# A change to a kernel

A Trainium2 kernel in Tile. Each change is traced through the code before it is run; then its result is given, and at the end why.

## The inputs

From the reference program:

~~~python
kernel_name = 'mk_decoder_preln_d1_seqx_r8_217c9c'
~~~

The reference program's inputs, by name, type and shape:

~~~text
x: float32 [64, 128, 128]
ctx_1024: float32 [64, 77, 128]
mask_BxSxS2_if1: int32 [64, 128, 77]
L0_attn_Wq: float32 [128, 128]
L0_attn_Wk: float32 [128, 128]
L0_attn_Wv: float32 [128, 128]
L0_attn_Wff: float32 [128, 128]
L0_attn_bff: float32 [128]
L0_xattn_Wq: float32 [128, 128]
L0_xattn_bq: float32 [128]
L0_xattn_Wk: float32 [128, 128]
L0_xattn_bk: float32 [128]
L0_xattn_Wv: float32 [128, 128]
L0_xattn_bv: float32 [128]
L0_xattn_Wo: float32 [128, 128]
L0_xattn_bo: float32 [128]
L0_ffn_Wp: float32 [128, 128]
L0_ffn_sim_matrix: float32 [8, 128]
L0_ffn_temperature: float32 []
L0_ffn_W1: float32 [8, 128, 512]
L0_ffn_b1: float32 [8, 512]
L0_ffn_W2: float32 [8, 512, 128]
L0_ffn_b2: float32 [8, 128]
~~~

## The kernel

This version passes the check below. Parts that the changes do not touch are left out, as marked.

~~~python
from contextlib import ExitStack, nullcontext
import concourse.bass as bass
import concourse.tile as tile
from concourse import mybir
from concourse.masks import make_identity
from concourse._compat import with_exitstack
F32 = mybir.dt.float32
I32 = mybir.dt.int32
BF16 = mybir.dt.bfloat16
AF = mybir.ActivationFunctionType
ALU = mybir.AluOpType
AX = mybir.AxisListType
P = 128
H = 16
DH = 8
HG = 4
NG = H // HG
GB = 4
EPS = 1e-5
# ... lines 20 to 26 stand in the diff
    ctx: ExitStack,
    tc: tile.TileContext,
    x: bass.AP,
    ctxT: bass.AP,
    mask: bass.AP,
    wqT: bass.AP, wkT: bass.AP, wvT: bass.AP, wffT: bass.AP, bff: bass.AP,
    cqT: bass.AP, bq: bass.AP, ckT: bass.AP, bk: bass.AP,
    cvT: bass.AP, bv: bass.AP, coT: bass.AP, bo: bass.AP,
    wp: bass.AP, wpT: bass.AP, sim: bass.AP, temperature: bass.AP,
    w1: bass.AP,
    b1: bass.AP,
    w2: bass.AP,
    b2: bass.AP,
    out: bass.AP,
):
    nc = tc.nc
    B, S, D = x.shape
    S2 = ctxT.shape[2]
    E, _, F = w1.shape
    NFC = F // P
    NGRP = B // GB
    T = GB * S
    const = ctx.enter_context(tc.tile_pool(name="const", bufs=1))
    xs = [const.tile([P, GB, D], F32, tag=f"xs{g}", name=f"xs{g}") for g in range(NGRP)]
    def load_x(g):
        if g < NGRP:
            nc.sync.dma_start(xs[g], x[g * GB : (g + 1) * GB].rearrange("b t d -> t b d"))
    def load(src, shape, name):
        t = const.tile(shape, F32, tag=name, name=name)
        nc.scalar.dma_start(t, src)
        return t
    load_x(0)
    wq_s, wk_s, wv_s = (
        load(w, [P, D], n) for w, n in ((wqT, "wq_s"), (wkT, "wk_s"), (wvT, "wv_s"))
    )
    bff_s = load(bff.partition_broadcast(P), [P, D], "bff_s")
    for g in range(1, 4):
        load_x(g)
    W = {}
    wpg = const.tile([P, D + E], F32, tag="wpg", name="wpg")
    def load_rest():
        for w, n in (
            (wffT, "wff_s"), (cqT, "cq_s"), (ckT, "ck_s"), (cvT, "cv_s"), (coT, "co_s"),
            (wp, "wp_s"),
        ):
            W[n] = load(w, [P, D], n)
        W["bq_s"] = load(bq.rearrange("(p o) -> p o", o=1), [P, 1], "bq_s")
        W["bk_s"] = load(bk.rearrange("(p o) -> p o", o=1), [P, 1], "bk_s")
        W["bv_s"] = load(bv.rearrange("(p o) -> p o", o=1), [P, 1], "bv_s")
        W["bo_s"] = load(bo.partition_broadcast(P), [P, D], "bo_s")
        W["sim_s"] = load(sim, [E, D], "sim_s")
        W["tmp_s"] = load(temperature.partition_broadcast(E), [E, 1], "tmp_s")
        nc.scalar.dma_start(wpg[:, 0:D], wpT)
    def finish_weights():
        nc.vector.tensor_scalar(W["bq_s"], W["bq_s"], float(DH) ** -0.5, None, ALU.mult)
        t = work.tile([P, P], F32, tag="bvb", name="bvb", bufs=1)
        nc.vector.tensor_copy(t, W["bv_s"].to_broadcast([P, P]))
        pb = ps_m.tile([P, D], F32, tag="mm", name="pb")
        nc.tensor.matmul(pb, t, W["co_s"], start=True, stop=True)
        nc.vector.tensor_tensor(W["bo_s"], pb, W["bo_s"], ALU.add)
# ... lines 87 to 104 stand in the diff
    make_identity(nc, ident)
    ioi = const.tile([P, E], I32, tag="ioi", name="ioi")
    nc.gpsimd.iota(ioi, pattern=[[1, E]], base=-E, channel_multiplier=0)
    iom = const.tile([P, E], F32, tag="iom", name="iom")
    nc.gpsimd.tensor_copy(iom, ioi)
    ident_b = const.tile([P, P], BF16, tag="ident_b", name="ident_b")
    nc.vector.tensor_copy(ident_b, ident)
    ones_f = const.tile([P, P], F32, tag="ones_f", name="ones_f")
    nc.gpsimd.memset(ones_f, 1.0)
    tri = const.tile([P, P], F32, tag="tri", name="tri")
    nc.gpsimd.affine_select(
        out=tri, in_=ones_f, compare_op=ALU.is_ge, fill=0.0, base=-1,
        pattern=[[1, P]], channel_multiplier=-1,
    )
    low = const.tile([P, E, E], F32, tag="low", name="low")
    nc.gpsimd.affine_select(
        out=low, in_=ones_f[:, : E * E].rearrange("p (e f) -> p e f", f=E),
        compare_op=ALU.is_ge, fill=0.0, base=0, pattern=[[1, E], [-1, E]], channel_multiplier=0,
    )
    MAXT = B * S // TILE
    tid = const.tile([P, 64], F32, tag="tid", name="tid")
    tii = const.tile([P, 64], I32, tag="tii", name="tii")
    nc.gpsimd.iota(tii, pattern=[[1, 64]], base=0, channel_multiplier=0)
    nc.gpsimd.tensor_copy(tid, tii)
    stat = const.tile([P, B, 2], F32, tag="stat", name="stat")
    rstd = const.tile([P, B], F32, tag="rstd", name="rstd")
    shift = const.tile([P, B], F32, tag="shift", name="shift")
    work = ctx.enter_context(tc.tile_pool(name="work", bufs=2))
    def stats(i):
        g, b = divmod(i, GB)
        st = work.tile([P, nc.vector.BN_STATS_DIM], F32, tag="st", name="st", bufs=4)
        nc.vector.bn_stats(st, xs[g][:, b, :])
        nc.vector.bn_aggr(stat[:, i, :], st)
    def inverse_root(r, v):
        t = work.tile([P, GB], F32, tag="newton", name="newton")[: v.shape[0], : v.shape[1]]
        nc.gpsimd.tensor_tensor(r, v, half_s[: v.shape[0], : v.shape[1]], ALU.pow)
# ... lines 141 to 163 stand in the diff
        )
    def transposed(psum, src, dst):
        tp = psum.tile([P, GB, P], F32, tag="mm", name="tp")
        for b in range(GB):
            nc.tensor.transpose(tp[:, b, :], src[:, b, :], ident)
        nc.scalar.copy(dst, tp.rearrange("p b t -> p (b t)"))
    ps_m = ctx.enter_context(tc.tile_pool(name="ps_m", bufs=2, space=bass.MemoryType.PSUM))
    hp = ctx.enter_context(tc.tile_pool(name="hp", bufs=1))
    big = ctx.enter_context(tc.tile_pool(name="big", bufs=1, space=bass.MemoryType.DRAM))
    prob = const.tile([P, B, 2], F32, tag="prob", name="prob")
    slot = const.tile([P, B, 2], I32, tag="slot", name="slot")
    slot_f = const.tile([P, B, 2], F32, tag="slot_f", name="slot_f")
    back = const.tile([P, B, 2], I32, tag="back", name="back")
    zero = const.tile([P, 1, D], F32, tag="zero", name="zero")
    nc.vector.memset(zero, 0.0)
    zero_s = zero.to_broadcast([P, TILE // P, D])
    class Part:
        def __init__(self, n, first, last):
            self.n, self.first, self.last = n, first, last
# ... lines 183 to 190 left out
            self.base = const.tile([P, E], F32, tag=f"base{n}", name=f"base{n}")
# ... lines 192 to 194 left out
        def spare(self, n):
            at = E * self.step + n * TILE
            nc.sync.dma_start(
                self.x[at : at + TILE, :].rearrange("(h p) d -> p h d", p=P), zero_s
            )
    parts = [Part(0, 0, SPLIT), Part(1, SPLIT, NGRP)]
    def gate_weights():
# ... lines 202 to 208 left out
        nc.gpsimd.tensor_tensor(rn, rn, sn, ALU.mult)
        nc.gpsimd.tensor_scalar(sq, W["sim_s"], rn, None, ALU.mult)
        pt = ps_m.tile([P, E], F32, tag="mm", name="pt")
        nc.tensor.transpose(pt, sq, ident[:E, :E])
        snT = work.tile([P, E], F32, tag="snT", name="snT", bufs=1)
        nc.vector.tensor_copy(snT, pt)
        pg = ps_m.tile([P, E], F32, tag="mm", name="pg")
        nc.tensor.matmul(pg, W["wp_s"], snT, start=True, stop=True)
        nc.vector.tensor_copy(wpg[:, D:], pg)
    def route(g):
        part = parts[g >= SPLIT]
        v = {}
        at = slice(g * GB, (g + 1) * GB)
        full = [P, GB, E]
        def over_e(t):
# ... lines 224 to 231 stand in the diff
        def project(h):
            if h == 0:
                v["ssq"], v["raw"] = tiny("ssq", (P, GB)), tiny("raw")
            pp = ps_m.tile([P, 2, D + E], F32, tag="mm", name="pp")
            for k in range(2):
                b = 2 * h + k
                nc.tensor.matmul(
                    pp[:, k, :], v["xT"][:, b * S : (b + 1) * S], wpg, start=True, stop=True
                )
            nc.vector.tensor_copy(v["raw"][:, 2 * h : 2 * h + 2, :], pp[:, :, D:])
            for k in range(2):
                b = 2 * h + k
                nc.scalar.activation(
                    pp[:, k, 0:D], pp[:, k, 0:D], AF.Square, accum_out=v["ssq"][:, b : b + 1]
                )
            if h == 1:
                nc.gpsimd.tensor_scalar(v["ssq"], v["ssq"], 1e-24, None, ALU.max)
                v["rn"] = tiny("rnorm", (P, GB))
                inverse_root(v["rn"], v["ssq"])
        ioe = iom.unsqueeze(1).to_broadcast(full)
        def largest(n):
            if n == 0:
                v["gate"] = tiny("gate")
                nc.vector.tensor_tensor(v["gate"], v["raw"], over_e(v["rn"]), ALU.mult)
                left = v["gate"]
            else:
                left = tiny("rest")
                nc.vector.scalar_tensor_tensor(
                    left.rearrange("p b e -> p (b e)"),
                    v["h", 0].rearrange("p b e -> p (b e)"), -3.0e38,
                    v["gate"].rearrange("p b e -> p (b e)"), ALU.mult, ALU.add,
                )
            m = v["v", n] = tiny(f"v{n}", (P, GB))
            nc.vector.tensor_reduce(m, left, AX.X, ALU.max)
            h = v["h", n] = tiny(f"h{n}")
            nc.vector.tensor_tensor(h, left, over_e(m), ALU.is_equal)
            nc.vector.tensor_tensor(h, h, ioe, ALU.mult)
            first = tiny(f"first{n}", (P, GB))
            nc.vector.tensor_reduce(first, h, AX.X, ALU.min)
            nc.vector.tensor_tensor(h, over_e(first), ioe, ALU.is_equal)
        def count():
# ... lines 273 to 290 left out
        def place():
            pr = ps_m.tile([P, GB * E], F32, tag="mm", name="pr")
# ... lines 293 to 298 left out
            row = tiny("row")
# ... lines 300 to 307 left out
            nc.vector.tensor_tensor(prob[:, at, 1], v["e"], p0, ALU.mult)
            for k in range(2):
                at_k = tiny(f"at{k}")
                nc.vector.tensor_tensor(at_k, row, v["h", k], ALU.mult)
                f = tiny(f"f{k}", (P, GB))
                nc.vector.tensor_reduce(f, at_k, AX.X, ALU.add)
                nc.vector.tensor_copy(slot_f[:, at, k], f)
                nc.vector.tensor_copy(slot[:, at, k], f)
            sending.extend(
                lambda behind, b=b, k=k: scatter(b, k, behind)
                for b in range(GB) for k in range(2)
            )
        def scatter(b, k, behind):
            i = nc.gpsimd.indirect_dma_start(
                out=part.x,
                out_offset=bass.IndirectOffsetOnAxis(ap=slot[:, g * GB + b, k : k + 1], axis=0),
                in_=v["xn"][:, b, :], in_offset=None,
            )
# ... lines 326 to 411 stand in the diff
    def apart(inst, group):
        tc.declare_no_dep(inst, group=group, reason="rows of their own")
        tc.add_to_no_dep_group(group, inst)
    def attention():
        jobs = [(cross, g) for cross in (False, True) for g in range(NGRP)]
        NB = len(jobs) * GB
        with (
            tc.tile_pool(name="heads", bufs=1) as heads,
            tc.tile_pool(name="grp", bufs=2) as grp,
            tc.tile_pool(name="unit", bufs=8) as unit,
            tc.tile_pool(name="rows", bufs=3, space=bass.MemoryType.DRAM) as dram,
            tc.tile_pool(name="ps_s", bufs=3, space=bass.MemoryType.PSUM) as ps_s,
            tc.tile_pool(name="ps_t", bufs=2, space=bass.MemoryType.PSUM) as ps_t,
            tc.tile_pool(name="ps_o", bufs=1, space=bass.MemoryType.PSUM) as ps_o,
        ):
            vms = [
                heads.tile([P, GB * NG, HG, 32], F32, tag=f"vm{n}", name=f"vm{n}")
                for n in range(3)
            ]
            last = heads.tile([P, NG], F32, tag="last", name="last")
            nc.gpsimd.memset(last, 1.0)
            for sign in (1, -1):
                nc.gpsimd.affine_select(
                    out=last, in_=last, compare_op=ALU.is_ge, fill=0.0, base=-31 * sign,
# ... lines 436 to 442 stand in the diff
                    for n in range(3)
# ... lines 444 to 455 stand in the diff
                if n >= len(jobs) or not jobs[n][0]:
                    return
                g = jobs[n][1]
                c = grp.tile([P, GB, S2], F32, tag="ctx", name="ctx")
                nc.sync.dma_start(c, ctxT[:, g * GB : (g + 1) * GB, :])
                m = grp.tile([P, GB, S2], I32, tag="mask", name="mask", bufs=1)
                nc.sync.dma_start(m, mask[g * GB : (g + 1) * GB].rearrange("b t k -> t b k"))
                G[n]["ctx"], G[n]["mask"] = c, m
            def prologue(n):
                cross, g = jobs[n]
                v = G[n]
                K = S2 if cross else S
                wq_, wk_, wv_ = (
# ... lines 469 to 477 stand in the diff
                        nc.gpsimd.tensor_scalar(
                            v["bias"], v["mask"], 0.0, NEG, ALU.is_equal, ALU.mult
                        )
                def trans():
                    v["xnT"] = grp.tile([P, T], F32, tag="xnT", name="xnT", bufs=1)
                    transposed(ps_m, v["xn"], v["xnT"])
                def spread(t, K, heads):
                    d = dram.tile([P, GB * K], F32, tag=f"d{K}", name="d")
# ... lines 486 to 492 stand in the diff
                            src[c],
                        )
                def query():
                    pq = ps_m.tile([P, T], F32, tag="mm", name="pq")
                    nc.tensor.matmul(pq, wq_, v["xnT"], start=True, stop=True)
                    qT = grp.tile([P, T], F32, tag="qT", name="qT", bufs=1)
                    if cross:
                        nc.scalar.activation(qT, pq, AF.Identity, bias=W["bq_s"], scale=scale)
                    else:
                        nc.scalar.activation(qT, pq, AF.Copy, scale=scale)
                    v["qh"] = qhs[n % 3]
                    spread(qT, S, v["qh"])
                def key():
                    src = v["ctx"].rearrange("p b k -> p (b k)") if cross else v["xnT"]
                    pk = ps_m.tile([P, GB * K], F32, tag="mm", name="pk")
                    nc.tensor.matmul(pk, wk_, src, start=True, stop=True)
                    kT = grp.tile([P, T], F32, tag="kT", name="kT", bufs=1)[:, : GB * K]
                    if cross:
                        nc.scalar.activation(kT, pk, AF.Identity, bias=W["bk_s"])
                    else:
                        nc.scalar.copy(kT, pk)
                    spread(kT, K, khs[n % 3])
                    v["kh"] = khs[n % 3].rearrange("p r b t -> p r (b t)")[:, :, 0 : GB * K]
                    v["kh"] = v["kh"].rearrange("p r (b t) -> p r b t", t=K)
                def value():
                    pv = ps_m.tile([P, GB, D], F32, tag="mm", name="pv")
                    for b in range(GB):
                        src = v["ctx"][:, b, :] if cross else v["xnT"][:, b * S : (b + 1) * S]
                        nc.tensor.matmul(pv[:K, b, :], src, wv_, start=True, stop=True)
                    v["v"] = vms[n % 3]
# ... lines 523 to 529 stand in the diff
                    if a is not None:
                        n, b = divmod(a, GB)
                        v = G[n]
                        K = S2 if jobs[n][0] else S
                        ps = ps_s.tile([P, HG, K], F32, tag="s", name="ps")
                        v["ps", b, x] = ps
                        rows = slice(32 * x, 32 * x + 31)
                        tiles.append((v, b, rows, ps, "qh", "kh"))
                    if t is not None:
                        n, b = divmod(t, GB)
                        v = G[n]
                        K = S2 if jobs[n][0] else S
                        pt = ps_t.tile([P, HG, S], F32, tag="t", name="pt")
                        v["pt", b, y] = pt
                        rows = slice(32 * y, 32 * y + 32)
                        tiles.append((v, b, rows, pt[:K], "kh", "qh"))
                for r in range(HG):
                    for v, b, rows, pt, still, moving in tiles:
# ... lines 548 to 551 left out
                for v, b, rows, pt, still, moving in tiles:
                    if "bias" in v:
                        one = (v["bias"][:, b, :], ident_b)
                        left, right = one if still == "kh" else one[::-1]
                        K = right.shape[-1]
# ... lines 557 to 569 left out
            def turn(n, p):
                v = G[n]
                m = v.pop(("m", p)).rearrange("p c r b -> p (c r b)")
                R = NG * HG * 2
                pm = ps_m.tile([P, P], F32, tag="mm", name="pm")
                nc.tensor.transpose(pm[:R], m, ident)
                mt = unit.tile([P, P], F32, tag="mt", name="mt", bufs=2)
                nc.scalar.copy(mt[:R], pm[:R])
                md = dram.tile([R, P], F32, tag="md", name="md")
                nc.scalar.dma_start(md, mt[:R])
                nc.sync.dma_start(
                    v["qh"][31::32, :, 2 * p : 2 * p + 2, :].rearrange("p r b q -> p r (b q)"),
                    md.rearrange("(c r b) q -> c r (b q)", c=NG, b=2),
                )
            def exps(i, c):
                n, b = divmod(i, GB)
# ... lines 586 to 592 stand in the diff
            def values(i):
                n, b = divmod(i, GB)
                v = G[n]
                K = S2 if jobs[n][0] else S
                if b % 2 == 0:
                    v["o"] = ps_o.tile([P, 2, S // 32, 2, 32], F32, tag="o", name="po")
                for j in range(HG):
                    first = j % 2 == 0
                    for c in range(NG):
                        w = v["v"][:K, b * NG + c].rearrange("p j w -> p (j w)")
                        at = 32 * j if first else 32 * j - 16
                        nc.tensor.matmul(
                            v["o"][32 * c : 32 * c + 32, b % 2, :, j // 2, :],
                            w[:, at : at + 32],
                            v["e", b, c][:K, j, :].rearrange("p (n q) -> p n q", q=32),
                            start=first, stop=not first,
                        )
                if b % 2:
                    n8 = 2 * S // 32
                    t1 = grp.tile([P, n8, HG, 16], F32, tag="t1", name="t1")
                    nc.vector.transpose(
                        t1.rearrange("p n j w -> p (n j w)"),
                        v["o"].rearrange("p b n r w -> p (b n r w)"),
                    )
                    t2 = grp.tile([P, n8, HG, DH], F32, tag="t2", name="t2")
                    def divide():
                        r = grp.tile([P, n8, HG], F32, tag="r", name="r")
                        nc.vector.reciprocal(r, t1[:, :, :, DH])
                        nc.vector.tensor_tensor(
                            t2, t1[:, :, :, 0:DH],
                            r.unsqueeze(3).to_broadcast([P, n8, HG, DH]), ALU.mult,
                        )
                    def back():
                        v["aT", b // 2] = grp.tile([P, 2, S], F32, tag="aT", name="aT")
                        nc.vector.transpose(
                            v["aT", b // 2].rearrange("p b q -> p (b q)"),
                            t2.rearrange("p n j d -> p (n j d)"),
                        )
                    soon.extend((divide, back))
            def project(n, p):
                cross, g = jobs[n]
                v = G[n]
                wo_ = W["co_s" if cross else "wff_s"]
                py = ps_m.tile([P, 2, D], F32, tag="mm", name="py")
                for k in range(2):
                    nc.tensor.matmul(
                        py[:, k, :], v["aT", p][:, k, :], wo_, start=True, stop=True
# ... lines 640 to 692 stand in the diff
                    near = (2, 3) if half == 0 else (0, 1)
                    score_tiles(a if do_a else None, far, t if do_t else None, near)
                    for x, y in zip(far, near):
                        if do_a:
# ... lines 697 to 721 stand in the diff
        V = [dict() for _ in range(N)]
        def fetch(t):
            v = V[t]
            v["x"] = ff.tile([P, 2, D], F32, tag="x", name="xr", bufs=4)
            v["w"] = ff.tile([P, WE], F32, tag="w", name="wr", bufs=4)
            with behind("SP"):
                row = nc.sync.value_load(
                    part.row[0:1, t : t + 1], min_val=0, max_val=E * part.step + (E - 2) * TILE
                )
            i = nc.sync.dma_start(
                v["x"], part.x[bass.ds(row, TILE), :].rearrange("(h p) d -> p h d", p=P)
            )
            after(i.ins, part.scatters)
            last["SP"] = i.ins
            with behind("DVE"):
                w = nc.vector.value_load(
                    part.wat[0:1, t : t + 1], min_val=0, max_val=(E - 1) * WE
# ... lines 739 to 741 left out
        def turn(t):
            v = V[t]
            tp = ps_m.tile([P, TILE], F32, tag="mm", name="tp")
            for h in range(2):
                nc.tensor.transpose(tp[:, h * P : (h + 1) * P], v["x"][:, h, :], ident)
            v["xT"] = ff.tile([P, TILE], F32, tag="xT", name="xT")
            nc.vector.tensor_copy(v["xT"], tp)
        def hidden(t):
            v = V[t]
            v["h"] = ff.tile([P, NFC, TILE], F32, tag="hT", name="hT")
            for c in range(NFC):
# ... lines 753 to 760 left out
                for n in (c - 1, c):
                    i = nc.scalar.activation(
                        v["h"][:, n, :], ph[:, n % 2, :], AF.Gelu,
                        bias=v["w"][:, WF + n : WF + n + 1],
# ... lines 765 to 799 left out
    def gather(part, ff, g, b):
        i = g * GB + b
        rows = []
# ... lines 803 to 811 left out
    def combine():
        g, b, rows = gathered.pop(0)
        for k, r in enumerate(rows):
            nc.vector.scalar_tensor_tensor(
                xs[g][:, b, :], r, prob[:, g * GB + b, k : k + 1], xs[g][:, b, :],
                ALU.mult, ALU.add,
            )
        if b == GB - 1:
            nc.sync.dma_start(out[g * GB : (g + 1) * GB].rearrange("b t d -> t b d"), xs[g])
    def after(inst, others):
        for o in others:
            tc.add_manual_dep(
                inst, o.name,
                mybir.DependencyInfo(mybir.DependencyClass.Sync, mybir.DependencyReason.DATA),
                reason="rows in DRAM",
            )
    with tc.manual_schedule(
        engines={
            mybir.EngineType.PE, mybir.EngineType.DVE, mybir.EngineType.Activation,
        }
# ... lines 832 to 850 stand in the diff
                    if len(gathered) > 2:
                        combine()
                    if done:
                        gather(parts[0], ff, *done.pop(0))
            experts(parts[1], ff, ps_h, ps_y, some)
            done += [(g, b) for g in range(SPLIT, NGRP) for b in range(GB)]
            while done or gathered:
                if done:
                    g, b = done.pop(0)
                    gather(parts[g >= SPLIT], ff, g, b)
# ... lines 861 to 869 left out
):
# ... lines 871 to 875 left out
    b1 = _np.asarray(L0_ffn_b1)
    ins = {
# ... lines 878 to 917 left out
~~~

## The check

Each version is built for the chip and then run in the instruction-level simulator with its race detector on. The run must end, and the outputs must be finite and agree with the reference within bounds. A version can fail by a data race, a semaphore race, a deadlock, NaN or inf, wrong values, a read of memory that it has not written, or a refusal by the build. The simulator fills memory that was never written with NaN and refuses most reads of bytes that still belong to an earlier tile. Tile gives a tile its slot at its first write; tiles of one tag take their slots in the order in which the code first writes them, while other ready work may be reordered; a deadlock over slots is found when the kernel is built.

## Change 1, to the kernel above

~~~diff
--- before.py
+++ after.py
@@ -20,7 +20,8 @@
 NEG = -(2.0 ** 100)
 LAG = 4
 TILE = 256
-LATER = (2, 3, 4, 5, 7, 8, 9, 10)
+LATER = (6, 7, 8, 10, 11, 12, 13)
+NORM = 2
 SPLIT = 11
 @with_exitstack
 def decoder_layer(
@@ -87,18 +88,17 @@
     WF = 2 * F
     WE = WF + NFC + D
     we_s = const.tile([P, E, WE], F32, tag="we_s", name="we_s")
-    def load_experts():
-        for e in range(E):
-            nc.sync.dma_start(we_s[:, e, 0:F], w1[e])
+    def load_expert(e):
+        nc.sync.dma_start(we_s[:, e, 0:F], w1[e])
+        nc.sync.dma_start(
+            we_s[:, e, F:WF].rearrange("p (c d) -> p c d", d=D),
+            w2[e].rearrange("(c f) d -> f c d", f=P),
+        )
+        if e == 0:
             nc.sync.dma_start(
-                we_s[:, e, F:WF].rearrange("p (c d) -> p c d", d=D),
-                w2[e].rearrange("(c f) d -> f c d", f=P),
-            )
-        nc.sync.dma_start(
-            we_s[:, :, WF : WF + NFC], b1.rearrange("p (e c) -> p e c", e=E)
-        )
-        for e in range(E):
-            nc.sync.dma_start(we_s[:, e, WF + NFC :], b2[e].partition_broadcast(P))
+                we_s[:, :, WF : WF + NFC], b1.rearrange("p (e c) -> p e c", e=E)
+            )
+        nc.sync.dma_start(we_s[:, e, WF + NFC :], b2[e].partition_broadcast(P))
     half_s = const.tile([P, GB], F32, tag="half_s", name="half_s")
     nc.gpsimd.memset(half_s, -0.5)
     ident = const.tile([P, P], F32, tag="ident", name="ident")
@@ -141,23 +141,22 @@
         nc.gpsimd.tensor_tensor(t, r, r, ALU.mult)
         nc.gpsimd.tensor_tensor(t, t, v, ALU.mult)
         nc.gpsimd.tensor_scalar(t, t, -0.5, 1.5, ALU.mult, ALU.add)
-        nc.gpsimd.tensor_tensor(r, r, t, ALU.mult)
+        return nc.gpsimd.tensor_tensor(r, r, t, ALU.mult)
     def root(g):
         at = slice(g * GB, (g + 1) * GB)
         v = work.tile([P, GB], F32, tag="var", name="var")
         nc.gpsimd.tensor_scalar(v, stat[:, at, 1], EPS, None, ALU.add)
         inverse_root(rstd[:, at], v)
         nc.gpsimd.tensor_tensor(shift[:, at], stat[:, at, 0], rstd[:, at], ALU.mult)
-        nc.gpsimd.tensor_scalar(shift[:, at], shift[:, at], -1.0, None, ALU.mult)
-    def normalised(g, tag="xn", bufs=1):
-        xn = work.tile([P, GB, D], F32, tag=tag, name=tag, bufs=bufs)
-        for b in range(GB):
-            i = g * GB + b
-            nc.scalar.activation(
-                xn[:, b, :], xs[g][:, b, :], AF.Identity,
-                bias=shift[:, i : i + 1], scale=rstd[:, i : i + 1],
-            )
-        return xn
+        return nc.gpsimd.tensor_scalar(shift[:, at], shift[:, at], -1.0, None, ALU.mult)
+    def normalised(v, g, b, tag="xn", bufs=2):
+        if b == 0:
+            v["xn"] = work.tile([P, GB, D], F32, tag=tag, name=tag, bufs=bufs)
+        i = g * GB + b
+        nc.scalar.activation(
+            v["xn"][:, b, :], xs[g][:, b, :], AF.Identity,
+            bias=shift[:, i : i + 1], scale=rstd[:, i : i + 1],
+        )
     def add_row(g, row):
         nc.gpsimd.tensor_tensor(
             xs[g], xs[g], row.unsqueeze(1).to_broadcast([P, GB, D]), ALU.add
@@ -224,8 +223,8 @@
             return t.unsqueeze(2).to_broadcast(full)
         def tiny(name, shape=(P, GB, E)):
             return hp.tile(list(shape), F32, tag=name, name=name)
-        def norm():
-            v["xn"] = normalised(g, "x3", 3)
+        def norm(b):
+            normalised(v, g, b, "x3", 3)
         def trans():
             v["xT"] = hp.tile([P, T], F32, tag="x3T", name="x3T")
             transposed(ps_m, v["xn"], v["xT"])
@@ -326,86 +325,96 @@
             apart(i.ins, f"x{part.n}")
             after(i.ins, behind)
             part.scatters.append(i.ins)
-        return [
-            norm, trans, lambda: project(0), lambda: project(1), lambda: largest(0),
+        return [lambda b=b: norm(b) for b in range(GB)], [
+            trans, lambda: project(0), lambda: project(1), lambda: largest(0),
             lambda: largest(1), count, place,
         ]
     def table(part):
-        pn = ps_m.tile([P, E], F32, tag="mm", name="pn")
-        nc.tensor.matmul(pn, ones_f, part.seen, start=True, stop=True)
         M = part.rows // TILE
         N = part.tiles
-        over = hp.tile([P, E, M], F32, tag="over", name="over", bufs=1)
-        need = hp.tile([P, M], F32, tag="need", name="need", bufs=1)
-        nc.vector.tensor_scalar(need, tid[:, :M], float(TILE), None, ALU.mult)
-        count = hp.tile([P, E], F32, tag="count", name="count", bufs=1)
-        nc.vector.tensor_copy(count, pn)
-        nc.vector.tensor_tensor(
-            over, count.unsqueeze(2).to_broadcast([P, E, M]),
-            need.unsqueeze(1).to_broadcast([P, E, M]), ALU.is_gt,
-        )
-        nt = hp.tile([P, E], F32, tag="nt", name="nt", bufs=1)
-        nc.vector.tensor_reduce(nt, over, AX.X, ALU.add)
-        acc = hp.tile([P, E, E], F32, tag="acc", name="acc", bufs=1)
-        nc.vector.tensor_tensor(
-            acc, low, nt.unsqueeze(1).to_broadcast([P, E, E]), ALU.mult
-        )
-        end = hp.tile([P, E], F32, tag="end", name="end", bufs=1)
-        nc.vector.tensor_reduce(end, acc, AX.X, ALU.add)
-        past = hp.tile([1, N, E], F32, tag="past", name="past", bufs=1)
-        nc.vector.tensor_tensor(
-            past, tid[:1, :N].unsqueeze(2).to_broadcast([1, N, E]),
-            end[:1].unsqueeze(1).to_broadcast([1, N, E]), ALU.is_ge,
-        )
-        ex = hp.tile([1, N], F32, tag="ex", name="ex", bufs=1)
-        nc.vector.tensor_reduce(ex, past, AX.X, ALU.add)
-        nc.vector.tensor_tensor(
-            past, past, nt[:1].unsqueeze(1).to_broadcast([1, N, E]), ALU.mult
-        )
-        be = hp.tile([1, N], F32, tag="be", name="be", bufs=1)
-        nc.vector.tensor_reduce(be, past, AX.X, ALU.add)
-        nc.vector.tensor_tensor(be, tid[:1, :N], be, ALU.subtract)
-        nc.vector.tensor_scalar(be, be, float(TILE), None, ALU.mult)
-        rw = hp.tile([1, N], F32, tag="rw", name="rw", bufs=1)
-        nc.vector.tensor_scalar(rw, ex, float(part.step), None, ALU.mult)
-        nc.vector.tensor_tensor(rw, rw, be, ALU.add)
-        part.row = hp.tile([1, N], I32, tag=f"prow{part.n}", name="prow", bufs=1)
-        nc.vector.tensor_copy(part.row, rw)
-        nc.vector.tensor_scalar(ex, ex, float(E - 1), float(WE), ALU.min, ALU.mult)
-        part.wat = hp.tile([1, N], I32, tag=f"pwat{part.n}", name="pwat", bufs=1)
-        nc.vector.tensor_copy(part.wat, ex)
-        nc.vector.tensor_tensor(count, count, part.base, ALU.add)
-        tail = hp.tile([1, E], I32, tag=f"tail{part.n}", name="tail", bufs=1)
-        nc.vector.tensor_copy(tail, count[:1])
-        def tail_zeros(e):
-            with behind("SP"):
-                r = nc.sync.value_load(
-                    tail[0:1, e : e + 1], min_val=e * part.step,
-                    max_val=e * part.step + part.rows,
-                )
-            i = nc.sync.dma_start(
-                part.x[bass.ds(r, TILE), :].rearrange("(h p) d -> p h d", p=P), zero_s
-            )
-            last["SP"] = i.ins
-            apart(i.ins, f"x{part.n}")
-            part.scatters.append(i.ins)
-        clearing.extend(lambda e=e: tail_zeros(e) for e in range(E))
+        v = {}
+        def tiny(name, shape, dtype=F32):
+            v[name] = hp.tile(list(shape), dtype, tag=name, name=name, bufs=1)
+            return v[name]
+        def needs():
+            pn = ps_m.tile([P, E], F32, tag="mm", name="pn")
+            nc.tensor.matmul(pn, ones_f, part.seen, start=True, stop=True)
+            nc.vector.tensor_copy(tiny("count", (P, E)), pn)
+            nc.vector.tensor_scalar(tiny("need", (P, M)), tid[:, :M], float(TILE), None, ALU.mult)
+            nc.vector.tensor_tensor(
+                tiny("over", (P, E, M)), v["count"].unsqueeze(2).to_broadcast([P, E, M]),
+                v["need"].unsqueeze(1).to_broadcast([P, E, M]), ALU.is_gt,
+            )
+        def sums():
+            nc.vector.tensor_reduce(tiny("nt", (P, E)), v["over"], AX.X, ALU.add)
+            nc.vector.tensor_tensor(
+                tiny("acc", (P, E, E)), low, v["nt"].unsqueeze(1).to_broadcast([P, E, E]),
+                ALU.mult,
+            )
+            nc.vector.tensor_reduce(tiny("end", (P, E)), v["acc"], AX.X, ALU.add)
+        def tails():
+            nc.vector.tensor_tensor(v["count"], v["count"], part.base, ALU.add)
+            tail = hp.tile([1, E], I32, tag=f"tail{part.n}", name="tail", bufs=1)
+            nc.vector.tensor_copy(tail, v["count"][:1])
+            def tail_zeros(e):
+                with behind("SP"):
+                    r = nc.sync.value_load(
+                        tail[0:1, e : e + 1], min_val=e * part.step,
+                        max_val=e * part.step + part.rows,
+                    )
+                i = nc.sync.dma_start(
+                    part.x[bass.ds(r, TILE), :].rearrange("(h p) d -> p h d", p=P), zero_s
+                )
+                last["SP"] = i.ins
+                apart(i.ins, f"x{part.n}")
+                part.scatters.append(i.ins)
+            clearing.extend(lambda e=e: tail_zeros(e) for e in range(E))
+        def experts_past():
+            nc.vector.tensor_tensor(
+                tiny("past", (1, N, E)), tid[:1, :N].unsqueeze(2).to_broadcast([1, N, E]),
+                v["end"][:1].unsqueeze(1).to_broadcast([1, N, E]), ALU.is_ge,
+            )
+        def expert():
+            nc.vector.tensor_reduce(tiny("ex", (1, N)), v["past"], AX.X, ALU.add)
+        def tiles_past():
+            nc.vector.tensor_tensor(
+                v["past"], v["past"], v["nt"][:1].unsqueeze(1).to_broadcast([1, N, E]), ALU.mult
+            )
+        def first():
+            nc.vector.tensor_reduce(tiny("be", (1, N)), v["past"], AX.X, ALU.add)
+        def places():
+            ex, be, rw = v["ex"], v["be"], tiny("rw", (1, N))
+            nc.vector.tensor_tensor(be, tid[:1, :N], be, ALU.subtract)
+            nc.vector.tensor_scalar(be, be, float(TILE), None, ALU.mult)
+            nc.vector.tensor_scalar(rw, ex, float(part.step), None, ALU.mult)
+            nc.vector.tensor_tensor(rw, rw, be, ALU.add)
+            part.row = hp.tile([1, N], I32, tag=f"prow{part.n}", name="prow", bufs=1)
+            nc.vector.tensor_copy(part.row, rw)
+            nc.vector.tensor_scalar(ex, ex, float(E - 1), float(WE), ALU.min, ALU.mult)
+            part.wat = hp.tile([1, N], I32, tag=f"pwat{part.n}", name="pwat", bufs=1)
+            nc.vector.tensor_copy(part.wat, ex)
         K = part.last - part.first
         every = slice(part.first * GB, part.last * GB)
-        less = hp.tile([P, E], F32, tag="less", name="less", bufs=1)
-        nc.vector.tensor_scalar(
-            less, nt, -float(TILE), float(part.step), ALU.mult, ALU.add
-        )
         sf = slot_f[:, every, :].rearrange("p b k -> p (b k)")
-        off = hp.tile([P, 2 * GB * SPLIT], F32, tag="off", name="off")[:, : 2 * GB * K]
-        one = hp.tile([P, 2 * GB * SPLIT], F32, tag="one", name="one")[:, : 2 * GB * K]
-        nc.vector.tensor_copy(off, sf)
-        for e in range(1, E):
+        def less():
             nc.vector.tensor_scalar(
-                one, sf, float(e * part.step), less[:, e - 1 : e], ALU.is_ge, ALU.mult
-            )
-            nc.vector.tensor_tensor(off, off, one, ALU.subtract)
-        nc.vector.tensor_copy(back[:, every, :].rearrange("p b k -> p (b k)"), off)
+                tiny("less", (P, E)), v["nt"], -float(TILE), float(part.step), ALU.mult, ALU.add
+            )
+            v["off"] = hp.tile([P, 2 * GB * SPLIT], F32, tag="off", name="off")[:, : 2 * GB * K]
+            nc.vector.tensor_copy(v["off"], sf)
+        def nearer(e):
+            one = hp.tile([P, 2 * GB * SPLIT], F32, tag="one", name="one")[:, : 2 * GB * K]
+            nc.vector.tensor_scalar(
+                one, sf, float(e * part.step), v["less"][:, e - 1 : e], ALU.is_ge, ALU.mult
+            )
+            nc.vector.tensor_tensor(v["off"], v["off"], one, ALU.subtract)
+            if e == E - 1:
+                nc.vector.tensor_copy(
+                    back[:, every, :].rearrange("p b k -> p (b k)"), v["off"]
+                )
+        return [
+            needs, sums, tails, experts_past, expert, tiles_past, first, places, less,
+        ] + [lambda e=e: nearer(e) for e in range(1, E)]
     last, newest, sending, clearing, gathered = {}, [None], [], [], []
     def behind(engine):
         return tc.issue_after(last[engine]) if engine in last else nullcontext()
@@ -436,7 +445,6 @@
                     pattern=[[-32 * sign, NG]], channel_multiplier=sign,
                 )
             one = heads.tile([P, 1], F32, tag="one", name="one")
-            nc.vector.tensor_reduce(one, last, AX.X, ALU.add)
             qhs, khs = (
                 [
                     heads.tile([P, HG, GB, S], F32, tag=f"{name}{n}", name=f"{name}{n}")
@@ -444,12 +452,13 @@
                 ]
                 for name in ("qh", "kh")
             )
-            def clean(n):
+            def clean(n, behind):
                 nc.vector.tensor_copy(
                     khs[n].rearrange("p r b t -> p (r b t)"), one.to_broadcast([P, HG * GB * S])
                 )
                 nc.vector.memset(qhs[n], 0.0)
-                nc.gpsimd.memset(vms[n], 0.0)
+                with tc.issue_after(behind):
+                    nc.gpsimd.memset(vms[n], 0.0)
                 nc.gpsimd.memset(vms[n][:, :, :, DH : DH + 1], 1.0)
             G = [dict() for _ in jobs]
             def loads(n):
@@ -469,9 +478,12 @@
                     (W["cq_s"], W["ck_s"], W["cv_s"]) if cross else (wq_s, wk_s, wv_s)
                 )
                 scale = float(DH) ** -0.5 if cross else float(D) ** -0.5
-                def norm():
-                    loads(n + 1)
-                    v["xn"] = normalised(g)
+                def norm(b):
+                    if b == 0:
+                        loads(n + 1)
+                    normalised(v, g, b)
+                    if b < GB - 1:
+                        return
                     add_row(g, W["bo_s"] if cross else bff_s)
                     if cross:
                         v["bias"] = grp.tile([P, GB, S2], BF16, tag="bias", name="bias", bufs=3)
@@ -486,7 +498,7 @@
                     nc.scalar.dma_start(d, t)
                     src = d.rearrange("(c r d) x -> c d r x", r=HG, d=DH)
                     for c in range(NG):
-                        nc.sync.dma_start(
+                        spread_[0] = nc.sync.dma_start(
                             heads[32 * c : 32 * c + DH].rearrange("p r b t -> p r (b t)")[
                                 :, :, 0 : GB * K
                             ],
@@ -523,7 +535,7 @@
                     dst = v["v"][:K, :, :, 0:DH]
                     got = pv[:K].rearrange("p b (q j d) -> p (b q) j d", j=HG, d=DH)
                     nc.scalar.copy(dst, got)
-                return [norm, trans, query, key, value]
+                return [lambda b=b: norm(b) for b in range(GB)], [trans, query, key, value]
             def score_tiles(a, far, t, near):
                 tiles = []
                 for x, y in zip(far, near):
@@ -586,7 +598,7 @@
                 v = G[n]
                 K = S2 if jobs[n][0] else S
                 pt = v.pop(("pt", b, c))
-                e = unit.tile([P, HG, P], F32, tag="e", name="e")
+                e = unit.tile([P, HG, P], F32, tag="e", name="e", bufs=6)
                 i = nc.scalar.activation(e[:K], pt[:K], AF.Exp)
                 newest[0] = i.ins
                 v["e", b, c] = e
@@ -640,53 +652,67 @@
                     )
                 at = slice(2 * p, 2 * p + 2)
                 nc.vector.tensor_tensor(xs[g][:, at, :], py, xs[g][:, at, :], ALU.add)
-                for b in (2 * p, 2 * p + 1):
-                    stats(g * GB + b)
-                if p == 1:
+                stats(g * GB + 2 * p)
+                def other():
+                    stats(g * GB + 2 * p + 1)
+                    if p == 0:
+                        return
                     root(g)
                     v.clear()
                     if cross:
-                        late.extend((now[0] + w, f) for w, f in zip(LATER, route(g)))
-                        if g == parts[g >= SPLIT].last - 1:
-                            late.append((0, lambda: table(parts[g >= SPLIT])))
-            late, soon, now = [], [], [0]
-            clean(0)
+                        norms, steps = route(g)
+                        bits.extend((now[0] + NORM + w, f) for w, f in enumerate(norms))
+                        late.extend((now[0] + w, f) for w, f in zip(LATER, steps))
+                        part = parts[g >= SPLIT]
+                        if g == part.last - 1:
+                            late.extend((0, f) for f in table(part))
+                soon.append(other)
+            late, soon, now, bits, spread_ = [], [], [0], [], [None]
+            def prepare(n):
+                norms, steps = prologue(n)
+                bits.extend((now[0] + 2 * w, f) for w, f in enumerate(norms))
+                return steps
             for i in range(GB):
                 stats(i)
-            root(0)
-            for f in prologue(0):
+            begun = root(0).ins
+            nc.vector.tensor_reduce(one, last, AX.X, ALU.add)
+            clean(0, begun)
+            norms, steps = prologue(0)
+            for f in norms + steps:
                 f()
-            load_rest()
             for g in (1, 2):
                 for i in range(GB):
                     stats(g * GB + i)
-                root(g)
-            clean(1)
-            todo = prologue(1)
-            def next_():
-                if todo:
-                    todo.pop(0)()
+                begun = root(g).ins
+                if g == 1:
+                    clean(1, begun)
+            load_rest()
+            norms, todo = prologue(1)
+            for f in norms:
+                f()
+            steps = []
             for s in range(NB + LAG + 3):
                 a, t, z = s, s - LAG, s - LAG - 1
-                n, b = divmod(s + 9, GB)
-                if 2 < n < NGRP:
-                    stats(s + 9)
-                    if b == GB - 1:
-                        root(n)
+                n, b = divmod(s + 12, GB)
                 if s % GB == 0:
-                    load_x(s // GB + 4)
+                    load_x(s // GB + 5)
+                    if s // GB + 2 < len(jobs):
+                        steps = prepare(s // GB + 2)
                 if s == 1:
-                    clean(2)
-                if s == 2 * GB:
-                    load_experts()
-                if s in range(3 * GB, 3 * GB + E - 1):
-                    for part in parts:
-                        part.spare(s - 3 * GB)
+                    clean(2, begun)
+                if s in range(3 * GB, 3 * GB + 2 * E, 2):
+                    with tc.issue_after(spread_[0].ins):
+                        load_expert((s - 3 * GB) // 2)
+                if s in range(8 * GB, 8 * GB + E - 1):
+                    with tc.issue_after(spread_[0].ins):
+                        for part in parts:
+                            part.spare(s - 8 * GB)
                 if s == 6 * GB:
                     todo.append(finish_weights)
                     todo.append(gate_weights)
-                if s % GB == 2 and s // GB + 2 < len(jobs):
-                    todo += prologue(s // GB + 2)
+                if s % GB == 3:
+                    todo += steps
+                    steps = []
                 do_a, do_t = a < NB, t in range(NB)
                 for half in range(2):
                     far = (0, 1) if half == 0 else (2, 3)
@@ -697,25 +723,42 @@
                             maxima(a, x)
                         if do_t:
                             exps(t, y)
+                    now[0] += 1
                     if soon:
                         soon.pop(0)()
-                    next_()
-                    now[0] += 1
+                    if half == s % 2 and n < NGRP:
+                        stats(s + 12)
+                        if b == GB - 1:
+                            root(n)
+                    if half == 0:
+                        if bits and bits[0][0] <= now[0]:
+                            bits.pop(0)[1]()
+                        if a % 2 == 0 and a in range(2, NB + 1):
+                            turn((a - 1) // GB, (a - 1) % GB // 2)
+                        if z in range(NB):
+                            values(z)
+                    else:
+                        for _ in range(2 if s % 2 or len(todo) > 4 else 1):
+                            if todo:
+                                todo.pop(0)()
+                        if bits and bits[0][0] <= now[0]:
+                            bits.pop(0)[1]()
                     if late and late[0][0] <= now[0]:
                         late.pop(0)[1]()
-                    if half == 0 and z in range(NB):
-                        values(z)
                     if sending:
                         sending.pop(0)([newest[0]])
                     if clearing:
                         clearing.pop(0)()
-                if len(todo) > 4:
-                    next_()
-                if a < NB and a % 2:
-                    todo.insert(0, lambda n=a // GB, p=a % GB // 2: turn(n, p))
                 if z in range(NB) and z % 2:
-                    todo.insert(1, lambda n=z // GB, p=z % GB // 2: project(n, p))
-            return soon + todo + [f for _, f in late]
+                    todo.insert(0, lambda n=z // GB, p=z % GB // 2: project(n, p))
+            def rest():
+                for queue in (soon, todo, bits, late):
+                    if queue:
+                        f = queue.pop(0)
+                        (f[1] if queue is bits or queue is late else f)()
+                        return True
+                return False
+            return rest
     def experts(part, ff, ps_h, ps_y, between):
         flat = we_s.rearrange("p e w -> p (e w)")
         N = part.tiles
@@ -832,19 +875,22 @@
     ):
         rest = attention()
         with (
-            tc.tile_pool(name="ff", bufs=3) as ff,
-            tc.tile_pool(name="ps_h", bufs=4, space=bass.MemoryType.PSUM) as ps_h,
-            tc.tile_pool(name="ps_y", bufs=2, space=bass.MemoryType.PSUM) as ps_y,
+            tc.tile_pool(name="ff", bufs=3, reuse_waits="tile") as ff,
+            tc.tile_pool(
+                name="ps_h", bufs=4, space=bass.MemoryType.PSUM, reuse_waits="tile"
+            ) as ps_h,
+            tc.tile_pool(
+                name="ps_y", bufs=2, space=bass.MemoryType.PSUM, reuse_waits="tile"
+            ) as ps_y,
         ):
             def more(t):
-                if rest and t % 2 == 1:
-                    rest.pop(0)()
+                rest()
                 if sending:
                     sending.pop(0)([newest[0]])
                 if clearing:
                     clearing.pop(0)()
             experts(parts[0], ff, ps_h, ps_y, more)
-            assert not rest and not sending and not clearing
+            assert not rest() and not sending and not clearing
             done = [(g, b) for g in range(SPLIT) for b in range(GB)]
             def some(t):
                 for _ in range(3):
~~~

### Trace

1. Hunks in order, without judgement.
- Constants: `LATER` becomes seven entries, `NORM = 2` is new.
- `load_experts` becomes `load_expert(e)`; it writes `we_s` from SP.
- `inverse_root` and `root` return an instruction. `normalised` writes one slice `b` per call into `v["xn"]`, tag `xn` with bufs 2.
- `route` returns two lists. `table` becomes a list of steps sharing tag-named `hp` tiles.
- `one` is reduced later; `clean` takes `behind`.
- `prologue` returns two lists; `spread_` remembers an SP DMA. `e` has bufs 6.
- `project` defers the second `stats`, `root` and `v.clear()` into `other`.
- Main loop: `stats(s + 12)`, `load_x(s // GB + 5)`, `prepare`, `bits`, and new places for `turn`, `values` and `todo`.
- Tail: `rest()` is a function; `ff`, `ps_h`, `ps_y` get `reuse_waits="tile"`.

2. Does `LATER` fit the steps of `route`? The second list is `trans`, `project(0)`, `project(1)`, `largest(0)`, `largest(1)`, `count`, `place`, so seven steps against seven offsets 6, 7, 8, 10, 11, 12, 13. `zip` drops nothing. The norms come due at now+2 to now+5, before the `trans` at now+6 if `bits` is not backed up.

3. Are the expert weights all written? `if s in range(3 * GB, 3 * GB + 2 * E, 2)` gives s = 12, 14, 16, ... with e = 0, 1, 2, ... up to E-1. Each e writes `0:F`, `F:WF` and `WF + NFC :`; e = 0 writes `WF : WF + NFC` for all experts. Every column range of `we_s` has a writer. `spread_[0]` is set by `query` in `prologue(0)`, which runs to the end before the loop, so `.ins` exists at s = 12. The edge is SP to SP, which fits `issue_after`.

4. Is `one` written before `clean(0, begun)` reads it? `nc.vector.tensor_reduce(one, last, AX.X, ALU.add)` stands just above `clean(0, begun)`, both on VectorE, and Tile tracks the dependency. `begun` is a GpSimd instruction from `root`, and the guarded memset is GpSimd too.

5. Space: `xn` gains one buffer of [128, 4, D] fp32. `transposed` writes [P, GB, P] from `src[:, b, :]`, so D is 128 and the growth is 2 KiB per partition. `e` loses two buffers of [128, 4, 128] fp32, 4 KiB. The `table` tiles keep their tags and shapes. No growth to total.

6. Now the loads of `xs` against their readers, since the loop index of both moved. Which groups are loaded? Before the loop: `load_x(0)`, then `for g in range(1, 4): load_x(g)`, which gives 1, 2, 3. That line lies between the hunk at 20 and the hunk at 87 and is unaltered. In the loop, at `s % GB == 0`, the old line `load_x(s // GB + 4)` gave 4 at s = 0, 5 at s = 4, 6 at s = 8. The new line `load_x(s // GB + 5)` gives 5 at s = 0, 6 at s = 4, 7 at s = 8. Group 4 appears in neither list.

7. Does group 4 exist? `SPLIT = 11` and `Part(1, SPLIT, NGRP)` needs NGRP above 11 for a nonempty second part, and `parts[1]` is used by `experts`. So `xs[4]` is a real tile, and `load_x`'s guard `if g < NGRP` does not hide it. A possible other writer: `add_row(4, ...)` writes `xs[4]` but reads it as its own input; `project` adds into `xs[g][:, at, :]` also with itself as input; `combine` does the same. None of these creates the data.

8. Who reads `xs[4]` first? The loop has `n, b = divmod(s + 12, GB)`. At s = 0 to 3 this is group 3, b = 0 to 3, which was loaded before the loop. At s = 4, n = 4 and b = 0; with `half == s % 2`, half 0, `stats(16)` runs `nc.vector.bn_stats(st, xs[g][:, b, :])` on `xs[4][:, 0, :]`. At s = 7 `root(4)` uses those statistics. At s = 8 `prepare(4)` queues `normalised`, which reads `xs[4]` on ScalarE. The first write to `xs[4]` in program order is the `add_row` after the last norm of that prologue, so `bn_stats` at s = 4 precedes any write. That read meets bytes that no instruction has written. A middle trip, s = 8: group 5 stats follow the load of 5 at s = 0, so groups from 5 on are sound. The last trips are held by `n < NGRP`.

9. Could the omitted lines load group 4? The omitted ranges (183-190, 192-194, 202-208, 273-290, 293-298, 300-307, 548-551, 557-569 and later) lie outside the changed text, and the old loop already loaded group 4 exactly once through the changed line. Nothing printed suggests a second load.

10. Remaining places, briefly. `turn` in half 0 at even a from 2 up to NB: a = 2 gives job 0, pair 0, whose maxima for b = 0 and 1 were issued at s = 0 and 1; a = NB gives the last job, pair 1. Every pair is turned once, and two s steps before the transposed scores of b = 0 at s = 4 (`LAG = 4`).

11. `prepare` at s = 0 pushes norms of job 2 due at now+0, 2, 4, 6 = 0 to 6. At s = 0 half 0, now is 1 and w = 0 pops; half 1, now is 2 and w = 1 pops; s = 1 half 1, now 4, w = 2; s = 2 half 1, now 6, w = 3. The steps enter `todo` at s = 3, after `xn` is whole. For job 3 at s = 4, `root(3)` was issued at s = 3 half 1. Order holds.

12. `table`: `needs` writes `count`, `need`, `over`; `sums` reads `over` and writes `nt`, `acc`, `end`; `tails` changes `count` after its use in `over`; `experts_past` to `places` follow list order; `less` precedes every `nearer(e)`. Each name is set before it is read. `reuse_waits="tile"` is a builder option; no verdict rests on it.

13. Weighing: the missing load of group 4 occurs on every schedule and is met early, at s = 4 of the attention loop, before anything else suspected. Its symptom is a VectorE read of SBUF that was never written; the NaN fill would carry into the statistics and outputs if the read itself were not reported, so a NaN report is the second choice. The forecast is a failure by a read of never-written memory in `bn_stats` on `xs[4]`.

Verdict before the run: it reads memory that it has not written, or goes out of bounds (chance of passing: 3 in 100).

### Result

The version deadlocked.

~~~text
DeadlockException: Deadlock detected!
Tile x3_14589 (needed by I-14590, InstActivation from kernel.py::156) is waiting for a slot of tag 'x3' (without tag= or offset=, a tile's tag is its name) of pool 'work' (bufs=3); all of that tag's slots are held by x3_13272, x3_13795, x3_14271.
Tile ahead_15133 (needed by I-15134, InstTensorCopy from kernel.py::281) is waiting for a slot of tag 'ahead' (without tag= or offset=, a tile's tag is its name) of pool 'hp' (bufs=1); all of that tag's slots are held by ahead_14647.
If the tiles on a line above must be live at the same time, raise bufs= for their tag or give some of them another tag.
  line 960, in kernel: with _tile.TileContext(nc) as tc:
~~~

## Trying a fix

The message has an `x3` tile waiting on three held ones; `ahead` likely follows from that stall. Count halves from `route(10)`. Its steps end at 13; `late.extend((0, f) for f in table(part))` then queues 8 + E steps, one per half. Group 11's steps, appended behind them, reach `place` at 20 + (8 + E) - 8 + 8 = 28 + E and its last scatter seven halves later. Norms run from `bits`, undelayed: group 14 writes `x3` at 34 while 11, 12, 13 hold all three slots. Those scatters wait on later `exps`, behind that write on ScalarE. Table steps therefore need their own queue; more `x3` buffers would cost space. Separately, steps 6 to 8 rightly found group 4 never loaded, a fault hidden behind this one; the first loads must include it.

~~~diff
--- before.py
+++ after.py
@@ -62,5 +62,5 @@
     )
     bff_s = load(bff.partition_broadcast(P), [P, D], "bff_s")
-    for g in range(1, 4):
+    for g in range(1, 5):
         load_x(g)
     W = {}
@@ -666,7 +666,7 @@
                         part = parts[g >= SPLIT]
                         if g == part.last - 1:
-                            late.extend((0, f) for f in table(part))
+                            late.append((0, lambda: tables.extend(table(part))))
                 soon.append(other)
-            late, soon, now, bits, spread_ = [], [], [0], [], [None]
+            late, soon, now, bits, spread_, tables = [], [], [0], [], [None], []
             def prepare(n):
                 norms, steps = prologue(n)
@@ -746,4 +746,6 @@
                     if late and late[0][0] <= now[0]:
                         late.pop(0)[1]()
+                    if tables:
+                        tables.pop(0)()
                     if sending:
                         sending.pop(0)([newest[0]])
@@ -753,5 +755,5 @@
                     todo.insert(0, lambda n=z // GB, p=z % GB // 2: project(n, p))
             def rest():
-                for queue in (soon, todo, bits, late):
+                for queue in (soon, todo, bits, late, tables):
                     if queue:
                         f = queue.pop(0)
~~~

Group 11 now loses at most one half, absorbed by the gap in `LATER`, so its scatters end near 28, before group 14 writes at 34. The table still starts after `place`, and `rest` drains it last. No tile is added. The new risk is interleaving table steps with route steps: a tag of pool `hp` shared by left-out lines could block VectorE. Group 4's load should prevent the NaN fault; a pass is likelier than not. Chance of passing: 66 in 100.

The patched version passed the check.

The run confirms that the check's deadlock is gone; the patched version was not run on a chip. The patch cures it: `tables` is served beside `late`, so routing keeps its pace and the table stays split. It gives up spacing, since one half may now issue a routing step and a table step. The group numbers are counted from the code, as the message has ids only; a group 14 exists, since `NGRP = B // GB` is 64 // 4 = 16. That `ahead` only follows from the `x3` stall is not shown, as it rests on left-out lines of `count` and `place`. No run tested `range(1, 5)` alone.

## Why change 1 failed

The rule comes from the code and the message: a first write that waits for a slot must not stand, on an in-order engine, ahead of something that the slot's last readers wait for. Before the change `norm` sat in the same `late` list as the steps that lead to the scatters, so a backlog delayed both alike, and `table` was a single entry there.

On a chip. The build stops while the instructions are being ordered, so no program exists and nothing reaches a chip.

The trace in hindsight. Step 12 is right about the order of the names but stopped short: it closed the table on "Each name is set before it is read" and never counted its entries in the shared queue. Step 2 likewise compared due times in `LATER` and did not ask when `late` would reach the steps. `late.pop(0)[1]()` once per half, against seven routing entries per eight halves and the table's added ones, would have shown the lag. No step set `x3`'s three buffers against it.

Steps 6 to 8 found a second fault in the code: the new `load_x(s // GB + 5)` skips group 4, and `stats` reads `xs[4]` at s = 4. The patched version removes it with `range(1, 5)`. Its symptom was never seen, because the build stopped first. Step 13 was therefore wrong to forecast it as the failure; a slot cycle found while building comes before any simulated read.

To carry over. When a step that first writes a rotating tile moves to another queue than the steps that free its slots, count entries against pops per trip for both queues at the busiest point, and compare the lag with `bufs`, including what the freeing instructions wait for.
